# A change to a kernel

A Trainium2 kernel in raw Bass. Each change is traced through the code before it is run; then its result is given, and at the end why.

## The inputs

From the reference program:

~~~python
kernel_name = 'mk_adaln_attn_ffn_d1_seqx_r8_685fd6'
~~~

The reference program's inputs, by name, type and shape:

~~~text
x: float32 [128, 32, 256]
cond_2048: float32 [128, 256]
L0_cond_W_ih: float32 [256, 768]
L0_cond_W_hh: float32 [256, 768]
L0_cond_b_ih: float32 [768]
L0_cond_b_hh: float32 [768]
L0_attn_Wq: float32 [256, 256]
L0_attn_bq: float32 [256]
L0_attn_Wk: float32 [256, 256]
L0_attn_bk: float32 [256]
L0_attn_Wv: float32 [256, 256]
L0_attn_bv: float32 [256]
L0_attn_Wo: float32 [256, 256]
L0_attn_bo: float32 [256]
L0_cond2_coupling: float32 [256, 256]
L0_cond2_bias: float32 [256]
L0_ffn_w_gate: float32 [832, 256]
L0_ffn_w_up: float32 [832, 256]
L0_ffn_w_down: float32 [256, 832]
~~~

## The kernel

This version passes the check below. Parts that the changes do not touch are left out, as marked.

~~~python
import math
from contextlib import ExitStack
import concourse.bass as bass
from concourse import mybir
F32 = mybir.dt.float32
BF16 = mybir.dt.bfloat16
FP16 = mybir.dt.float16
F32R = mybir.dt.float32r
ALU = mybir.AluOpType
ACT = mybir.ActivationFunctionType
X = mybir.AxisListType.X
T = 32
B = 128
NI = 832
NK = 7
DT = 0.01
EPSILON = 0.08
ALPHA = 0.7
BETA = 0.8
CLAMP = 20.0
HALF = 1536.0
MAGIC = 12582912.0 + 0x6600
TINY = 1e-5
def bulk_units():
    first = [("gi", 0, m) for m in range(6)]
    at_step = []
    for t in range(T):
        n, i = divmod(t, 2)
        here = [("gi", n + 1, 3 * i + m) for m in range(3)] if n < 15 else []
        here += [("qk", n - 1, 2 * i + m) for m in range(2)] if n > 0 else []
        at_step.append(here)
    last = [("qk", 15, i) for i in range(4)]
    number = {u: i for i, u in enumerate(first + sum(at_step, []) + last)}
    return first, at_step, last, number
def build(nc, xT, condT, wih, whh, bih, bhh, wq, wk, wv, wo, bqkvo, coupT, cbias, wgT, wuT, wdT, out):
    c = DT / 2
    K1 = EPSILON * c
    A = K1 * BETA
    SH = ALPHA / BETA
    n2 = 1 - A + A * A
    n3 = 1 - 2 * A * n2
    U = 3 / K1
    kap = c * K1
    c4 = c / U
    decay = 1 - (A / 3) * (1 + 2 * (1 - A) + 2 * n2 + n3)
    p_of = (1 - A, n2, n3)
    horner = (decay / n3, n3 / (2 * n2), n2 / (1 - A), 2 * (1 - A))
    cube = (c / 3, c / 3, 2 * c / 3, c / 9)
    own = (3 + 3 / c, 3.0, 3.0, 3 + 3 / c)
    of_ps = (c4, c4, 2 * c4, c4 / 3)
    with ExitStack() as ctx:
        def sb(name, shape, dt=F32):
            return ctx.enter_context(nc.sbuf_tensor(name, shape, dt))
        def sem(name):
            return ctx.enter_context(nc.semaphore(name))
        PS = ctx.enter_context(nc.psum_tensor("PS", [128, 8, 512], F32))
        x_s = sb("x_s", [128, 2, T * B])
# ... lines 58 to 69 left out
        ident = sb("ident", [128, 128])
# ... lines 71 to 73 left out
        wmean = sb("wmean", [128, 4])
# ... lines 75 to 78 left out
        two = lambda a: a.rearrange("p (m n) -> p m n", m=2)
        raw = lambda a: a.bitcast(F32R)
        flat = lambda a: a.rearrange("p k n -> p (k n)")
        cm = lambda a, m: a[:, m * 128:(m + 1) * 128]
# ... lines 83 to 102 left out
        PR, PN, PZ = PS[:, 0, 0:256], PS[:, 1, 0:256], PS[:, 2, 0:256]
# ... lines 104 to 108 left out
        PT = [big[:, 2048 + 2048 * r:4096 + 2048 * r].rearrange("p (u n) -> p u n", u=16) for r in range(2)]
# ... lines 110 to 120 left out
        areas = [h_all[:, 2240:4096], h_all[:, 5888:8192], flat(q_s[:, :, :]), big[:, :]]
        def take(n):
            if pos[0] + n > areas[0].shape[1]:
                areas.pop(0)
                pos[0] = 0
            at = pos[0]
            pos[0] += n
            return areas[0][:, at:at + n]
        coupU = halves(take(512))
        id_s2, id_z2, id_z3 = (take(128) for _ in range(3))
        qn = [take(256) for _ in range(2)]
        pn = [take(256) for _ in range(2)]
        qs = [take(256) for _ in range(3)]
        th = take(256)
        w_ = take(256)
        u_ = [take(256) for _ in range(3)]
        W_ = [take(256) for _ in range(3)]
        v1, t1, v2, t2, t3, t4, qu = (take(256) for _ in range(7))
        qf = take(256)
        ob = [take(256) for _ in range(2)]
        sg, hN = take(NI), take(NI)
        hf = take(NK * 128)
        sm_ = take(32)
        mag = take(2)
        qiT = halves(take(128).bitcast(BF16))
        hqT = take(NK * 64).bitcast(BF16).rearrange("p (k n) -> p k n", k=NK)
        bfh = lambda bank, a, n: PS[:, bank, a:a + n // 2].bitcast(FP16)
        low = lambda a: a.bitcast(FP16).rearrange("p (n two) -> p n two", two=2)[:, :, 0]
        PQ, sqP = PS[:, 0:2, 0:128], PS[:, 4, 0:256]
        pg, po, ph = PS[:, 2:4, 0:416], PS[:, 5, 0:256], bfh(7, 0, NK * 128)
        pq, px, pqi = PS[:, 6, 0:256], PS[:, 6, 0:256], bfh(6, 256, 256)
        drive = k_s[:, 0, 1792:3840].rearrange("p (r k n) -> p r k n", r=2, k=2)
        I_at = lambda t: drive[:, t // 4 % 2, :, t % 4 * B:(t % 4 + 1) * B]
        x1n = [k_s[:, 1, 1792 + 256 * r:2048 + 256 * r] for r in range(2)]
        by416 = lambda a: a.rearrange("p (s n) -> p s n", s=2)
        q_at = lambda i, a, n=1: sm_[:, 4 * (i % 4) + a:4 * (i % 4) + a + n]
        h_at = lambda i, a, n=1: sm_[:, 16 + 4 * (i % 4) + a:16 + 4 * (i % 4) + a + n]
        pk = [min(128, NI - k * 128) for k in range(NK)]
        ld_wih = [sem(f"ld_wih{i}") for i in range(3)]
        ld_x0 = [sem("ld_x0a"), sem("ld_x0b")]
# ... lines 161 to 177 left out
        s_mx, s_sm, s_sum, s_ri, s_P, s_PT, s_F, s_add = (
            sem(n) for n in ("s_mx", "s_sm", "s_sum", "s_ri", "s_P", "s_PT", "s_F", "s_add"))
        s_wz, s_abs, s_wsum, s_wmean, s_wrec, s_wup, s_wlow, s_wq, s_wd = (
            sem(n) for n in ("s_wz", "s_abs", "s_wsum", "s_wmean", "s_wrec", "s_wup", "s_wlow", "s_wq", "s_wd"))
        s_q0, s_cb, s_mag, s_cp = sem("s_q0"), sem("s_cb"), sem("s_mag"), sem("s_cp")
        s_x1t, s_x1k, s_dr = sem("s_x1t"), sem("s_x1k"), sem("s_dr")
        s_th, s_sq, s_w, s_ps, s_next, s_seed = (sem(n) for n in ("s_th", "s_sq", "s_w", "s_ps", "s_next", "s_seed"))
        s_t3, s_t4, s_p, s_q = (sem(n) for n in ("s_t3", "s_t4", "s_p", "s_q"))
        s_pu, s_W = ([sem(f"{n}{i}") for i in range(3)] for n in ("s_pu", "s_W"))
        s_v1, s_t1, s_v2, s_t2 = (sem(n) for n in ("s_v1", "s_t1", "s_v2", "s_t2"))
        s_turnq, s_turnqi, s_gate, s_up, s_turnh, s_down = (
            sem(n) for n in ("s_turnq", "s_turnqi", "s_gate", "s_up", "s_turnh", "s_down"))
        s_red, s_inv1, s_s1, s_f1, s_hN, s_mxh, s_inv2, s_s2, s_f2, s_out = (
            sem(n) for n in ("s_red", "s_inv1", "s_s1", "s_f1", "s_hN", "s_mxh", "s_inv2", "s_s2", "s_f2", "s_out"))
        s_qf, s_qiT, s_sg, s_hf, s_hqT = (sem(n) for n in ("s_qf", "s_qiT", "s_sg", "s_hf", "s_hqT"))
        s_st = [sem("s_st0"), sem("s_st1")]
        first, at_step, last, number = bulk_units()
        numbered = {n: u for u, n in number.items()}
        def slot_free(e, u):
            if number[u] >= 5:
                kind, a, b = numbered[number[u] - 5]
                if kind == "gi":
                    e.wait_ge(s_gi, 6 * a + b + 1)
                else:
                    e.wait_ge(s_qk, 4 * a + b + 1)
# ... lines 203 to 241 left out
        def tensor(pe):
# ... lines 243 to 334 left out
            def weight_sum(w):
                pe.wait_ge(s_abs, w + 1)
                pe.matmul(PS[:, 7, w:w + 1], ones[:, :], wsum[:, w:w + 1], start=True, stop=True).then_inc(s_wsum, 1)
# ... lines 338 to 353 left out
            for i in range(10):
# ... lines 355 to 359 left out
                if i >= 2:
                    if i in (5, 6, 7):
                        pe.wait_ge(s_add, 2 * (i - 2))
                        weight_sum(i - 5)
                    project(i - 2, 0)
# ... lines 365 to 368 left out
                if 1 <= i < 8:
                    feats_of(i - 1)
            def add(m, w, x):
                return pe.matmul(PS[:, m, 0:128], w, x, start=False, stop=True, skip_group_check=True)
            def coupled(slot):
                pe.wait_ge(s_th, 2 * slot + 1)
                for m in range(2):
                    add(m, coupU[:, 0, m * 128:(m + 1) * 128], cm(th, 0))
                pe.wait_ge(s_th, 2 * slot + 2)
                for m in range(2):
                    add(m, coupU[:, 1, m * 128:(m + 1) * 128], cm(th, 1)).then_inc(s_ps, 1)
            pe.wait_ge(s_cp, 4)
            for t in range(T + 3):
                rk = t < T
                if 0 <= t - 1 < T:
                    i = t - 1
                    if i:
                        pe.wait_ge(s_qiT, i)
                    if i >= 2:
                        pe.wait_ge(s_x1k, i - 1)
                    for k in range(2):
                        pe.wait_ge(s_q, 2 * i + k + 1)
                        r = pe.transpose(cm(pq, k), cm(qn[t % 2], k), ident[:, :])
                    r.then_inc(s_turnq, 1)
                if rk:
                    pe.wait_ge(s_seed, 4 * t + 1)
                    coupled(4 * t)
                if 0 <= t - 3 < T:
                    i = t - 3
                    if i:
                        pe.wait_ge(s_hqT, i)
                    pe.wait_ge(s_hf, i + 1)
                    for k in range(NK):
                        r = pe.transpose(ph[:, k * 128:(k + 1) * 128], low(hf[:, k * 128:(k + 1) * 128]), identh[:, :])
# ... lines 403 to 412 left out
                    r.then_inc(s_up, 1)
                if rk:
                    pe.wait_ge(s_seed, 4 * t + 2)
                    coupled(4 * t + 1)
                if 0 <= t - 1 < T:
                    pe.wait_ge(s_qf, t)
                    for k in range(2):
                        r = pe.transpose(cm(pqi, k), low(cm(qf, k)), identh[:, :])
                    r.then_inc(s_turnqi, 1)
                if 0 <= t - 3 < T:
                    i = t - 3
                    if i:
                        pe.wait_ge(s_out, i)
                    else:
                        pe.wait_ge(s_wd, 2)
                    pe.wait_ge(s_hqT, i + 1)
                    for k in range(NK):
                        r = pe.matmul(po, hqT[0:pk[k], k, :], wd_q[0:pk[k], k, :], start=k == 0, stop=k == NK - 1)
                    r.then_inc(s_down, 1)
                if rk:
                    pe.wait_ge(s_seed, 4 * t + 3)
                    for m in range(2):
                        add(m, id_s2, cm(qs[0], m))
                    coupled(4 * t + 2)
                if 0 <= t - 2 < T:
                    pe.wait_ge(s_qiT, min(t, T))
                    for k in range(2):
                        r = pe.transpose(cm(px, k), x_s[:, k, (t - 2) * B:(t - 1) * B], ident[:, :])
                    r.then_inc(s_x1t, 1)
                if rk:
                    pe.wait_ge(s_seed, 4 * t + 4)
                    for m in range(2):
                        add(m, id_z2, cm(qs[0], m))
                    for m in range(2):
                        add(m, id_z3, cm(qs[1], m))
                    coupled(4 * t + 3)
                if 0 <= t - 1 < T:
                    i = t - 1
                    if i:
                        pe.wait_ge(s_hN, 2 * i)
                    else:
                        pe.wait_ge(s_wq, 1)
                    pe.wait_ge(s_qiT, i + 1)
                    for g in range(2):
                        for k in range(2):
# ... lines 458 to 460 left out
        def scalar(ac):
            def gi_out(u):
                kind, n, m = u
                if n == 0 and m == 0:
                    ac.wait_ge(s_bg, 2)
                ac.wait_ge(s_bulk, number[u] + 1)
                ac.activation(gi[:, n % 2, m, :], bulk_bank(u), ACT.Identity, bias=bg[:, m:m + 1]).then_inc(s_gi, 1)
            for u in first:
                gi_out(u)
# ... lines 470 to 485 left out
            def keep_values(i, hf):
                if i >= 2 and hf == 0:
                    ac.wait_ge(s_pv, i - 1)
                ac.wait_ge(s_Vp, 2 * i + hf + 1)
                ac.activation(Vs[i % 2][:, 2 * hf:2 * hf + 2, :].rearrange("p g n -> p (g n)"), PS[:, 4, :],
                              ACT.Copy).then_inc(s_V, 1)
            def keep_scores(i):
                if i:
                    ac.wait_ge(s_sm, i)
                else:
                    ac.wait_ge(s_hb, T)
                ac.wait_ge(s_S, i + 1)
                for r in quads:
                    o = ac.activation(Sc[r], banks[r, :, r], ACT.Copy, scale=0.5)
                o.then_inc(s_sc, 1)
            def keep_feats(i):
                four = lambda a, kk: a[:, kk, :].rearrange("p (g n) -> p g n", g=4)
                if 0 < i < 7:
                    ac.wait_ge(s_o, 2 * i)
                ac.wait_ge(s_pv, i + 1)
                for kk in range(2):
                    o = ac.activation(raw(four(f_hi[i], kk)), feats[:, :, kk, :], ACT.Identity,
                                      bias=ba[:, 2, kk:kk + 1])
                o.then_inc(s_fhi, 1)
            def weight_abs(w):
                ac.wait_ge(ld_wd if w == 2 else ld_w[w], 32 if w == 2 else 16)
                if w == 1:
                    ac.wait_ge(s_Vp, 8)
                if w == 2:
                    ac.wait_ge(s_wz, 1)
                    ac.wait_ge(s_Vp, 10)
                ac.activation(w_dst[w], w_src[w], ACT.Abs, accum_out=wsum[:, w:w + 1]).then_inc(s_abs, 1)
# ... lines 518 to 532 left out
            def drive_block(n, k):
                ac.activation(drive[:, n % 2, k, :], x_s[:, k, n * 512:(n + 1) * 512], ACT.Identity,
                              bias=cb[:, k:k + 1], scale=U).then_inc(s_dr, 1)
            def stage(slot):
                s = slot % 4
                src = qn[slot // 4 % 2] if s == 0 else qs[s - 1]
                for m in range(2):
                    if slot == 0:
                        ac.wait_ge(s_q0, 1)
                    elif s == 0:
                        ac.wait_ge(s_q, slot // 2 - 1 + m)
                    else:
                        ac.wait_ge(s_next, 2 * slot - 1 + m)
                    ac.activation(cm(th, m), cm(src, m), ACT.Tanh).then_inc(s_th, 1)
                ac.activation(sqP, src, ACT.Square, scale=math.sqrt(cube[s])).then_inc(s_sq, 1)
            ac.wait_ge(s_cb, 1)
            ac.wait_ge(s_add, 16)
            for k in range(2):
                drive_block(0, k)
            for t in range(T + 3):
                rk = t < T
                if rk:
                    stage(4 * t)
                if 0 <= t - 2 < T:
                    i = t - 2
                    ac.wait_ge(s_f1, i + 1)
                    ac.wait_ge(s_gate, i + 1)
                    ac.activation(by416(sg), pg, ACT.Silu, scale=q_at(i, 2)).then_inc(s_sg, 1)
                if rk:
                    stage(4 * t + 1)
                if 0 <= t - 1 < T:
                    i = t - 1
                    if i == 0:
                        ac.wait_ge(s_mag, 2)
                    ac.wait_ge(s_s1, i + 1)
                    ac.activation(qf, pq, ACT.Identity, scale=q_at(i, 1), bias=mag[:, 0:1]).then_inc(s_qf, 1)
                if 0 <= t - 3 < T:
                    ac.wait_ge(s_turnh, t - 2)
                    ac.activation(hqT, ph.rearrange("p (k n) -> p k n", k=NK), ACT.Copy, bias=-HALF).then_inc(s_hqT, 1)
                if rk:
                    stage(4 * t + 2)
                if 0 <= t - 1 < T:
                    ac.wait_ge(s_turnqi, t)
                    ac.activation(qiT, pqi.rearrange("p (k n) -> p k n", k=2), ACT.Copy, bias=-HALF).then_inc(s_qiT, 1)
                n, k = divmod(t + 3, 4)
                if k < 2 and n < 8:
                    if n >= 2:
                        ac.wait_ge(s_W[2], 4 * n - 4)
                    drive_block(n, k)
                if rk:
                    stage(4 * t + 3)
                if 0 <= t - 2 < T:
                    i = t - 2
                    if i >= 2:
                        ac.wait_ge(s_out, i - 1)
                    ac.wait_ge(s_x1t, i + 1)
                    ac.activation(x1n[i % 2], px, ACT.Copy).then_inc(s_x1k, 1)
                    ac.wait_ge(s_s2, i + 1)
                    ac.activation(hf[:, 0:NI], hN, ACT.Identity, scale=h_at(i, 1), bias=mag[:, 0:1]).then_inc(s_hf, 1)
        def vector(ve):
            ve.wait_ge(ld_b, 32)
            ve.tensor_tensor(bg[:, 0:4], bi[:, 0:4], bh[:, 0:4], ALU.add).then_inc(s_bg, 1)
            ve.tensor_copy(bg[:, 4:6], bi[:, 4:6]).then_inc(s_bg, 1)
            for i in range(3):
                ve.wait_ge(ld_wih[i], 16)
            ve.tensor_copy(raw(wih_hi), wih_s).then_inc(s_wih, 1)
            ve.wait_ge(ld_x0[1], 32)
            ve.tensor_copy(raw(x_hi[1]), x_s[:, :, 256:512]).then_inc(s_x1, 1)
            ve.wait_ge(s_x1, 1)
            ve.tensor_tensor(raw(x_lo[1]), x_s[:, :, 256:512], x_hi[1], ALU.subtract).then_inc(s_x1, 1)
            ve.wait_ge(s_wih, 1)
            ve.tensor_tensor(raw(wih_lo), wih_s, wih_hi, ALU.subtract).then_inc(s_wih, 1)
            ve.wait_ge(ld_wqk, 32)
            ve.tensor_copy(raw(wqk_hi), wqk_s).then_inc(s_wqk, 1)
            ve.wait_ge(s_wqk, 1)
            ve.tensor_tensor(raw(wqk_lo), wqk_s, wqk_hi, ALU.subtract).then_inc(s_wqk, 1)
            def qk_out(u):
                kind, j, i = u
                w, m = divmod(i, 2)
                dst = (q_s, k_s)[w][:, m, :].rearrange("p (b t) -> p t b", t=T)[:, 2 * j:2 * j + 2, :]
                if j == 0 and i == 0:
                    ve.wait_ge(ld_ba, 16)
                ve.wait_ge(s_bulk, number[u] + 1)
                ve.tensor_scalar(dst, bulk_bank(u).rearrange("p (t b) -> p t b", t=2), ba[:, w, m:m + 1], None,
                                 ALU.add).then_inc(s_qk, 1)
            for t in range(T):
                n, col = t // 2, t % 2 * B
# ... lines 620 to 674 left out
            def maximum(i):
                ve.wait_ge(s_sc, i + 1)
                ve.tensor_reduce(mx, Sc, X, ALU.max).then_inc(s_mx, 1)
                if i:
                    ve.wait_ge(s_e, i)
                ve.wait_ge(s_mx, i + 1)
                ve.tensor_tensor(Sm, Sc, bc(mx), ALU.subtract).then_inc(s_sm, 1)
            def normal(i):
                ve.wait_ge(s_e, i + 1)
                ve.tensor_reduce(sm, Ee, X, ALU.add).then_inc(s_sum, 1)
                ve.wait_ge(s_sum, i + 1)
                ve.reciprocal(ri, sm).then_inc(s_ri, 1)
                ve.wait_ge(s_ri, i + 1)
                ve.tensor_tensor(Pn, Ee, bc(ri), ALU.mult).then_inc(s_P, 1)
# ... lines 689 to 697 left out
            def keep_feats(i):
                four = lambda a, kk: a[:, kk, :].rearrange("p (g n) -> p g n", g=4)
                ve.wait_ge(s_fhi, i + 1)
                for kk in range(2):
                    o = ve.scalar_tensor_tensor(raw(four(f_lo[i], kk)), feats[:, :, kk, :], ba[:, 2, kk:kk + 1],
                                                four(f_hi[i], kk), ALU.add, ALU.subtract)
                o.then_inc(s_F, 1)
            def residual(i, m):
                xd = x_s[:, m, :].rearrange("p (t b) -> p t b", b=B)[:, :, 16 * i:16 * i + 16]
                ve.wait_ge(s_o, 2 * i + m + 1)
                ve.scalar_tensor_tensor(xd, PS[:, out_bank(i, m), :].rearrange("p (b t) -> p t b", t=T),
                                        ba[:, 3, m:m + 1], xd, ALU.add, ALU.add).then_inc(s_add, 1)
            def weight_mean(w):
                ve.wait_ge(s_wsum, w + 1)
                ve.tensor_scalar(wmean[:, w:w + 1], PS[:, 7, w:w + 1], 1.0 / (NI * 256), TINY, ALU.mult,
                                 ALU.max).then_inc(s_wmean, 1)
            def weight_scale(w):
                ve.wait_ge(s_wmean, w + 1)
                ve.reciprocal(wscale[:, w:w + 1], wmean[:, w:w + 1]).then_inc(s_wrec, 1)
                ve.wait_ge(s_wrec, w + 1)
                ve.tensor_scalar(w_dst[w], w_src[w], wscale[:, w:w + 1], 0.5, ALU.mult, ALU.is_gt).then_inc(s_wup, 1)
            def weight_lower(w):
                ve.wait_ge(s_wup, w + 1)
                ve.tensor_scalar(w_src[w], w_src[w], wscale[:, w:w + 1], -0.5, ALU.mult, ALU.is_lt).then_inc(s_wlow, 1)
            def weight_half(at):
                ve.wait_ge(s_wlow, 3)
                ve.tensor_tensor(w_dst[2][:, at:at + 896], w_dst[2][:, at:at + 896], w_src[2][:, at:at + 896],
                                 ALU.subtract).then_inc(s_wd, 1)
            for i in range(10):
                if i == 9:
# ... lines 728 to 730 left out
                    ve.tensor_copy(qn[0], condf)
                    ve.tensor_scalar(pn[0], condf, SH, U, ALU.subtract, ALU.mult).then_inc(s_q0, 1)
                    ve.wait_ge(ld_cb, 16)
                    ve.tensor_scalar(cb[:, :], cb[:, :], SH, U, ALU.subtract, ALU.mult).then_inc(s_cb, 1)
                if i == 8:
                    keep_feats(7)
# ... lines 737 to 761 left out
            ve.wait_ge(s_pv, 8)
            ve.memset(mag, MAGIC).then_inc(s_mag, 1)
            ve.memset(hf[:, NI:NK * 128], MAGIC).then_inc(s_mag, 1)
            def seed(slot):
                t, s = divmod(slot, 4)
                q, p = qn[t % 2], pn[t % 2]
                if s == 0:
                    if t:
                        ve.wait_ge(s_p, t)
                    else:
                        ve.wait_ge(s_add, 16)
                    ve.wait_ge(s_dr, 2 * (t // 4) + 2)
                    if t:
                        ve.wait_ge(s_next, 2 * slot)
                    ve.tensor_tensor(PQ, I_at(t), two(p), ALU.subtract).then_inc(s_seed, 1)
                else:
                    k = ((1 - kap) / c4, (1 + 2 * A * kap) / (2 * c4), -(1 + 2 * A * A * kap) / c4)[s - 1]
                    ve.wait_ge(s_W[s - 1], t + 1)
                    ve.wait_ge(s_next, 2 * slot)
                    ve.scalar_tensor_tensor(PQ, two(q), k, two(W_[s - 1]), ALU.mult, ALU.add).then_inc(s_seed, 1)
            def cubic(slot, src):
                s = slot % 4
                ve.wait_ge(s_sq, slot + 1)
                ve.scalar_tensor_tensor(w_, sqP, cube[s] * own[s], src, ALU.subtract, ALU.mult).then_inc(s_w, 1)
            def nexts(slot, dst):
                ve.wait_ge(s_w, slot + 1)
                for m in range(2):
                    ve.wait_ge(s_ps, 2 * slot + m + 1)
                    ve.scalar_tensor_tensor(cm(dst, m), PS[:, m, 0:128], of_ps[slot % 4], cm(w_, m), ALU.mult,
                                            ALU.subtract).then_inc(s_next, 1)
            for t in range(T + 3):
                q = qn[t % 2]
                rk = t < T
                if rk:
                    seed(4 * t)
                if 0 <= t - 1 < T:
                    i = t - 1
                    ve.wait_ge(s_turnq, i + 1)
                    ve.tensor_reduce(q_at(i, 0), pq, X, ALU.max, apply_absolute_value=True).then_inc(s_red, 1)
                    ve.wait_ge(s_red, i + 1)
                    ve.tensor_scalar(q_at(i, 0), q_at(i, 0), TINY, 1.0 / 127.0, ALU.max, ALU.mult).then_inc(s_inv1, 1)
                    ve.wait_ge(s_inv1, i + 1)
                    ve.reciprocal(q_at(i, 1), q_at(i, 0)).then_inc(s_s1, 1)
                    ve.tensor_scalar(q_at(i, 2, 2), wmean[:, 0:2], q_at(i, 0), None, ALU.mult).then_inc(s_f1, 1)
                if rk:
                    cubic(4 * t, q)
                    nexts(4 * t, qs[0])
                if rk:
                    seed(4 * t + 1)
                if t == 0:
                    weight_scale(2)
                if 0 <= t - 2 < T:
                    i = t - 2
                    if i:
                        ve.wait_ge(s_hf, i)
                    ve.wait_ge(s_up, i + 1)
                    for g in range(2):
                        at = slice(g * 416, (g + 1) * 416)
                        ve.scalar_tensor_tensor(hN[:, at], pg[:, g], q_at(i, 3), sg[:, at], ALU.mult,
                                                ALU.mult).then_inc(s_hN, 1)
                if rk:
                    cubic(4 * t + 1, qs[0])
                    nexts(4 * t + 1, qs[1])
                if rk:
                    seed(4 * t + 2)
                if t == 0:
                    weight_lower(2)
                if t < T - 1:
                    ve.wait_ge(s_t2, t + 1)
                    ve.scalar_tensor_tensor(t3, t2, horner[2], qs[1], ALU.mult, ALU.add).then_inc(s_t3, 1)
                if 0 <= t - 2 < T:
                    i = t - 2
                    ve.wait_ge(s_hN, 2 * i + 2)
                    ve.tensor_reduce(h_at(i, 0), hN, X, ALU.max, apply_absolute_value=True).then_inc(s_mxh, 1)
                if rk:
                    cubic(4 * t + 2, qs[1])
                    nexts(4 * t + 2, qs[2])
                if rk:
                    seed(4 * t + 3)
                if 0 <= t - 2 < T:
                    i = t - 2
                    ve.wait_ge(s_mxh, i + 1)
                    ve.tensor_scalar(h_at(i, 0), h_at(i, 0), TINY, 1.0 / 127.0, ALU.max, ALU.mult).then_inc(s_inv2, 1)
                    ve.wait_ge(s_inv2, i + 1)
                    ve.reciprocal(h_at(i, 1), h_at(i, 0)).then_inc(s_s2, 1)
                    ve.tensor_scalar(h_at(i, 2), wmean[:, 2:3], h_at(i, 0), None, ALU.mult).then_inc(s_f2, 1)
                if t == 0:
                    weight_half(0)
                if t < T - 1:
                    ve.wait_ge(s_t3, t + 1)
                    ve.wait_ge(s_next, 8 * t + 6)
                    ve.scalar_tensor_tensor(t4, t3, horner[3], qs[2], ALU.mult, ALU.add).then_inc(s_t4, 1)
                    ve.wait_ge(s_t4, t + 1)
                    ve.tensor_scalar(pn[(t + 1) % 2], t4, (CLAMP - SH) * U, (-CLAMP - SH) * U, ALU.min,
                                     ALU.max).then_inc(s_p, 1)
                if 0 <= t - 3 < T:
                    i = t - 3
                    if i >= 2:
                        ve.wait_ge(s_st[i % 2], 16 * (i // 2))
                    ve.wait_ge(s_f2, i + 1)
                    ve.wait_ge(s_x1k, i + 1)
                    ve.wait_ge(s_down, i + 1)
                    ve.scalar_tensor_tensor(ob[i % 2], po, h_at(i, 2), x1n[i % 2], ALU.mult,
                                            ALU.add).then_inc(s_out, 1)
                if rk:
                    cubic(4 * t + 3, qs[2])
                    nexts(4 * t + 3, qu)
                    for m in range(2):
                        ve.wait_ge(s_next, 8 * t + 7 + m)
                        ve.tensor_scalar(cm(qn[(t + 1) % 2], m), cm(qu, m), CLAMP, -CLAMP, ALU.min,
                                         ALU.max).then_inc(s_q, 1)
                if t == 0:
                    weight_half(896)
        def gpsimd(po_):
            po_.memset(ones[:, :], 1.0).then_inc(s_const, 1)
            po_.memset(ident[:, :], 0.0).then_inc(s_const, 1)
            po_.wait_ge(s_const, 2)
            po_.affine_select(out=ident[:, :], in_=ident[:, :], compare_op=ALU.not_equal, fill=1.0, base=0,
                              pattern=[[-1, 128]], channel_multiplier=1).then_inc(s_const, 1)
            po_.wait_ge(s_const, 3)
            po_.tensor_copy(identh[:, :], ident[:, :]).then_inc(s_const, 1)
            for t in range(T):
                n, col = t // 2, t % 2 * B
# ... lines 885 to 888 left out
                if t < T - 1:
                    po_.wait_ge(s_hi, t + 1)
                    po_.tensor_tensor(raw(lo), hn, hi, ALU.subtract).then_inc(s_hlo, 1)
                if n < 14:
                    at = (n + 2) * 256 + col
                    po_.wait_ge(s_xhi, t + 1)
                    po_.tensor_tensor(raw(x_lo[n % 2][:, :, col:col + B]), x_s[:, :, at:at + B],
                                      x_hi[n % 2][:, :, col:col + B], ALU.subtract).then_inc(s_xlo, 1)
            po_.wait_ge(s_qk, 64)
            po_.wait_ge(s_hb, T)
            for r in range(2):
                po_.memset(PT[r][:, :, :], 0.0).then_inc(s_zero, 1)
            for i in range(9):
                if i < 7:
# ... lines 903 to 906 left out
                    po_.wait_ge(s_vhi, i + 1)
                    po_.tensor_tensor(raw(lo), src, hi, ALU.subtract).then_inc(s_split, 1)
                if i == 6:
                    po_.wait_ge(s_wlow, 1)
                    po_.tensor_tensor(w_dst[0], w_dst[0], w_src[0], ALU.subtract).then_inc(s_wq, 1)
                if i == 8:
                    po_.wait_ge(ld_coup, 16)
                    po_.wait_ge(s_Vp, 16)
                    po_.tensor_scalar(coupU, coup, U, 0.0, ALU.mult, ALU.add).then_inc(s_cp, 1)
                    for dst, f in ((id_s2, -kap / c4), (id_z2, (1 + 2 * A * kap) / c4), (id_z3, (2 - 2 * kap) / c4)):
                        po_.tensor_scalar(dst, ident[:, :], f, 0.0, ALU.mult, ALU.add).then_inc(s_cp, 1)
                    po_.wait_ge(s_wlow, 2)
                    po_.tensor_tensor(w_dst[1], w_dst[1], w_src[1], ALU.subtract).then_inc(s_wq, 1)
            for t in range(T):
                q, p = qn[t % 2], pn[t % 2]
                if t:
                    po_.wait_ge(s_p, t)
                else:
                    po_.wait_ge(s_q0, 1)
                for u, done, f in zip(u_, s_pu, p_of):
                    po_.tensor_scalar(u, p, -f, 0.0, ALU.mult, ALU.add).then_inc(done, 1)
                po_.wait_ge(s_dr, 2 * (t // 4) + 2)
                for u, W, have, done in zip(u_, W_, s_pu, s_W):
                    po_.wait_ge(have, t + 1)
                    po_.tensor_tensor(two(W), two(u), I_at(t), ALU.add).then_inc(done, 1)
                if t < T - 1:
                    po_.tensor_scalar(v1, p, horner[0], 0.0, ALU.mult, ALU.add).then_inc(s_v1, 1)
                    if t:
                        po_.wait_ge(s_q, 2 * t)
                    po_.wait_ge(s_v1, t + 1)
                    po_.tensor_tensor(t1, v1, q, ALU.add).then_inc(s_t1, 1)
                    po_.wait_ge(s_t1, t + 1)
                    po_.tensor_scalar(v2, t1, horner[1], 0.0, ALU.mult, ALU.add).then_inc(s_v2, 1)
                    po_.wait_ge(s_v2, t + 1)
                    po_.wait_ge(s_next, 8 * t + 2)
                    po_.tensor_tensor(t2, v2, qs[0], ALU.add).then_inc(s_t2, 1)
        block = ctx.enter_context(nc.Block())
        block.tensor(tensor)
        block.scalar(scalar)
# ... lines 946 to 948 left out
def kernel(x, cond_2048, L0_cond_W_ih, L0_cond_W_hh, L0_cond_b_ih, L0_cond_b_hh, L0_attn_Wq, L0_attn_bq,
# ... lines 950 to 955 left out
    def cols(b):
        return np.asarray(b).reshape(-1, 128).T
# ... lines 958 to 970 left out
    args = [nc.dram_tensor(k, v.shape, mb.dt.from_np(v.dtype), kind="ExternalInput").ap() for k, v in arrays.items()]
    out = nc.dram_tensor("out", (128, 32, 256), mb.dt.float32, kind="ExternalOutput").ap()
# ... lines 973 to 976 left out
~~~

## The check

Each version is built for the chip and then run in the instruction-level simulator with its race detector on. The run must end, and the outputs must be finite and agree with the reference within bounds. A version can fail by a data race, a semaphore race, a deadlock, NaN or inf, wrong values, a read of memory that it has not written, or a refusal by the build. The simulator fills memory that was never written with NaN and refuses most reads of bytes that still belong to an earlier tile.

## Change 1, to the kernel above

~~~diff
--- before.py
+++ after.py
@@ -127,20 +127,19 @@
             pos[0] += n
             return areas[0][:, at:at + n]
         coupU = halves(take(512))
-        id_s2, id_z2, id_z3 = (take(128) for _ in range(3))
+        id_q1, id_s2, id_z3 = (take(128) for _ in range(3))
         qn = [take(256) for _ in range(2)]
         pn = [take(256) for _ in range(2)]
         qs = [take(256) for _ in range(3)]
         th = take(256)
         w_ = take(256)
-        u_ = [take(256) for _ in range(3)]
-        W_ = [take(256) for _ in range(3)]
-        v1, t1, v2, t2, t3, t4, qu = (take(256) for _ in range(7))
+        u3, uz, W3, WZ, dq, t1, t2, t3, t4 = (take(256) for _ in range(9))
         qf = take(256)
         ob = [take(256) for _ in range(2)]
         sg, hN = take(NI), take(NI)
         hf = take(NK * 128)
-        sm_ = take(32)
+        sm_ = take(64)
+        wvec = take(8)
         mag = take(2)
         qiT = halves(take(128).bitcast(BF16))
         hqT = take(NK * 64).bitcast(BF16).rearrange("p (k n) -> p k n", k=NK)
@@ -148,13 +147,14 @@
         low = lambda a: a.bitcast(FP16).rearrange("p (n two) -> p n two", two=2)[:, :, 0]
         PQ, sqP = PS[:, 0:2, 0:128], PS[:, 4, 0:256]
         pg, po, ph = PS[:, 2:4, 0:416], PS[:, 5, 0:256], bfh(7, 0, NK * 128)
-        pq, px, pqi = PS[:, 6, 0:256], PS[:, 6, 0:256], bfh(6, 256, 256)
+        pq, px, pqi = PS[:, 6, 0:256], PS[:, 5, 256:512], bfh(6, 256, 256)
         drive = k_s[:, 0, 1792:3840].rearrange("p (r k n) -> p r k n", r=2, k=2)
         I_at = lambda t: drive[:, t // 4 % 2, :, t % 4 * B:(t % 4 + 1) * B]
         x1n = [k_s[:, 1, 1792 + 256 * r:2048 + 256 * r] for r in range(2)]
         by416 = lambda a: a.rearrange("p (s n) -> p s n", s=2)
-        q_at = lambda i, a, n=1: sm_[:, 4 * (i % 4) + a:4 * (i % 4) + a + n]
-        h_at = lambda i, a, n=1: sm_[:, 16 + 4 * (i % 4) + a:16 + 4 * (i % 4) + a + n]
+        q_at = lambda i, a, n=1: sm_[:, 8 * (i % 4) + a:8 * (i % 4) + a + n]
+        h_at = lambda i, a, n=1: sm_[:, 32 + 8 * (i % 4) + a:32 + 8 * (i % 4) + a + n]
+        wide = lambda a, n: a.broadcast_to([128, n])
         pk = [min(128, NI - k * 128) for k in range(NK)]
         ld_wih = [sem(f"ld_wih{i}") for i in range(3)]
         ld_x0 = [sem("ld_x0a"), sem("ld_x0b")]
@@ -183,12 +183,12 @@
         s_x1t, s_x1k, s_dr = sem("s_x1t"), sem("s_x1k"), sem("s_dr")
         s_th, s_sq, s_w, s_ps, s_next, s_seed = (sem(n) for n in ("s_th", "s_sq", "s_w", "s_ps", "s_next", "s_seed"))
         s_t3, s_t4, s_p, s_q = (sem(n) for n in ("s_t3", "s_t4", "s_p", "s_q"))
-        s_pu, s_W = ([sem(f"{n}{i}") for i in range(3)] for n in ("s_pu", "s_W"))
-        s_v1, s_t1, s_v2, s_t2 = (sem(n) for n in ("s_v1", "s_t1", "s_v2", "s_t2"))
+        s_u3, s_uz, s_W3, s_WZ, s_dq, s_t1, s_t2 = (
+            sem(n) for n in ("s_u3", "s_uz", "s_W3", "s_WZ", "s_dq", "s_t1", "s_t2"))
         s_turnq, s_turnqi, s_gate, s_up, s_turnh, s_down = (
             sem(n) for n in ("s_turnq", "s_turnqi", "s_gate", "s_up", "s_turnh", "s_down"))
-        s_red, s_inv1, s_s1, s_f1, s_hN, s_mxh, s_inv2, s_s2, s_f2, s_out = (
-            sem(n) for n in ("s_red", "s_inv1", "s_s1", "s_f1", "s_hN", "s_mxh", "s_inv2", "s_s2", "s_f2", "s_out"))
+        s_red, s_tq, s_s1, s_hN, s_mxh, s_thh, s_s2, s_osc, s_out, s_wvec = (
+            sem(n) for n in ("s_red", "s_tq", "s_s1", "s_hN", "s_mxh", "s_thh", "s_s2", "s_osc", "s_out", "s_wvec"))
         s_qf, s_qiT, s_sg, s_hf, s_hqT = (sem(n) for n in ("s_qf", "s_qiT", "s_sg", "s_hf", "s_hqT"))
         s_st = [sem("s_st0"), sem("s_st1")]
         first, at_step, last, number = bulk_units()
@@ -378,14 +378,12 @@
                 for m in range(2):
                     add(m, coupU[:, 1, m * 128:(m + 1) * 128], cm(th, 1)).then_inc(s_ps, 1)
             pe.wait_ge(s_cp, 4)
-            for t in range(T + 3):
+            for t in range(T + 4):
                 rk = t < T
                 if 0 <= t - 1 < T:
                     i = t - 1
                     if i:
                         pe.wait_ge(s_qiT, i)
-                    if i >= 2:
-                        pe.wait_ge(s_x1k, i - 1)
                     for k in range(2):
                         pe.wait_ge(s_q, 2 * i + k + 1)
                         r = pe.transpose(cm(pq, k), cm(qn[t % 2], k), ident[:, :])
@@ -413,6 +411,8 @@
                     r.then_inc(s_up, 1)
                 if rk:
                     pe.wait_ge(s_seed, 4 * t + 2)
+                    for m in range(2):
+                        add(m, id_q1, cm(qn[t % 2], m))
                     coupled(4 * t + 1)
                 if 0 <= t - 1 < T:
                     pe.wait_ge(s_qf, t)
@@ -422,7 +422,8 @@
                 if 0 <= t - 3 < T:
                     i = t - 3
                     if i:
-                        pe.wait_ge(s_out, i)
+                        pe.wait_ge(s_osc, i)
+                        pe.wait_ge(s_x1k, i)
                     else:
                         pe.wait_ge(s_wd, 2)
                     pe.wait_ge(s_hqT, i + 1)
@@ -435,14 +436,16 @@
                         add(m, id_s2, cm(qs[0], m))
                     coupled(4 * t + 2)
                 if 0 <= t - 2 < T:
-                    pe.wait_ge(s_qiT, min(t, T))
+                    i = t - 2
+                    if i == 0:
+                        pe.wait_ge(s_add, 16)
+                    else:
+                        pe.wait_ge(s_x1k, i)
                     for k in range(2):
-                        r = pe.transpose(cm(px, k), x_s[:, k, (t - 2) * B:(t - 1) * B], ident[:, :])
+                        r = pe.transpose(cm(px, k), x_s[:, k, i * B:(i + 1) * B], ident[:, :])
                     r.then_inc(s_x1t, 1)
                 if rk:
                     pe.wait_ge(s_seed, 4 * t + 4)
-                    for m in range(2):
-                        add(m, id_z2, cm(qs[0], m))
                     for m in range(2):
                         add(m, id_z3, cm(qs[1], m))
                     coupled(4 * t + 3)
@@ -549,15 +552,21 @@
             ac.wait_ge(s_add, 16)
             for k in range(2):
                 drive_block(0, k)
-            for t in range(T + 3):
+            for t in range(T + 4):
                 rk = t < T
                 if rk:
                     stage(4 * t)
                 if 0 <= t - 2 < T:
                     i = t - 2
-                    ac.wait_ge(s_f1, i + 1)
+                    ac.wait_ge(s_tq, i + 1)
                     ac.wait_ge(s_gate, i + 1)
                     ac.activation(by416(sg), pg, ACT.Silu, scale=q_at(i, 2)).then_inc(s_sg, 1)
+                if 0 <= t - 4 < T:
+                    i = t - 4
+                    if i >= 2:
+                        ac.wait_ge(s_st[i % 2], 16 * (i // 2))
+                    ac.wait_ge(s_down, i + 1)
+                    ac.activation(ob[i % 2], po, ACT.Copy, scale=h_at(i, 2)).then_inc(s_osc, 1)
                 if rk:
                     stage(4 * t + 1)
                 if 0 <= t - 1 < T:
@@ -565,7 +574,7 @@
                     if i == 0:
                         ac.wait_ge(s_mag, 2)
                     ac.wait_ge(s_s1, i + 1)
-                    ac.activation(qf, pq, ACT.Identity, scale=q_at(i, 1), bias=mag[:, 0:1]).then_inc(s_qf, 1)
+                    ac.activation(qf, pq, ACT.Identity, scale=q_at(i, 4), bias=mag[:, 0:1]).then_inc(s_qf, 1)
                 if 0 <= t - 3 < T:
                     ac.wait_ge(s_turnh, t - 2)
                     ac.activation(hqT, ph.rearrange("p (k n) -> p k n", k=NK), ACT.Copy, bias=-HALF).then_inc(s_hqT, 1)
@@ -574,21 +583,25 @@
                 if 0 <= t - 1 < T:
                     ac.wait_ge(s_turnqi, t)
                     ac.activation(qiT, pqi.rearrange("p (k n) -> p k n", k=2), ACT.Copy, bias=-HALF).then_inc(s_qiT, 1)
+                if 0 <= t - 3 < T:
+                    i = t - 3
+                    if i >= 2:
+                        ac.wait_ge(s_out, i - 1)
+                    ac.wait_ge(s_x1t, i + 1)
+                    ac.wait_ge(s_down, i + 1)
+                    ac.activation(x1n[i % 2], px, ACT.Copy).then_inc(s_x1k, 1)
                 n, k = divmod(t + 3, 4)
                 if k < 2 and n < 8:
                     if n >= 2:
-                        ac.wait_ge(s_W[2], 4 * n - 4)
+                        ac.wait_ge(s_seed, 16 * (n - 1) - 3)
+                        ac.wait_ge(s_WZ, 4 * n - 4)
                     drive_block(n, k)
                 if rk:
                     stage(4 * t + 3)
                 if 0 <= t - 2 < T:
                     i = t - 2
-                    if i >= 2:
-                        ac.wait_ge(s_out, i - 1)
-                    ac.wait_ge(s_x1t, i + 1)
-                    ac.activation(x1n[i % 2], px, ACT.Copy).then_inc(s_x1k, 1)
                     ac.wait_ge(s_s2, i + 1)
-                    ac.activation(hf[:, 0:NI], hN, ACT.Identity, scale=h_at(i, 1), bias=mag[:, 0:1]).then_inc(s_hf, 1)
+                    ac.activation(hf[:, 0:NI], hN, ACT.Identity, scale=h_at(i, 4), bias=mag[:, 0:1]).then_inc(s_hf, 1)
         def vector(ve):
             ve.wait_ge(ld_b, 32)
             ve.tensor_tensor(bg[:, 0:4], bi[:, 0:4], bh[:, 0:4], ALU.add).then_inc(s_bg, 1)
@@ -762,23 +775,32 @@
             ve.wait_ge(s_pv, 8)
             ve.memset(mag, MAGIC).then_inc(s_mag, 1)
             ve.memset(hf[:, NI:NK * 128], MAGIC).then_inc(s_mag, 1)
-            def seed(slot):
-                t, s = divmod(slot, 4)
-                q, p = qn[t % 2], pn[t % 2]
-                if s == 0:
-                    if t:
-                        ve.wait_ge(s_p, t)
-                    else:
-                        ve.wait_ge(s_add, 16)
-                    ve.wait_ge(s_dr, 2 * (t // 4) + 2)
-                    if t:
-                        ve.wait_ge(s_next, 2 * slot)
-                    ve.tensor_tensor(PQ, I_at(t), two(p), ALU.subtract).then_inc(s_seed, 1)
+            ve.wait_ge(s_wmean, 3)
+            ve.memset(wvec, 1.0 / 127.0).then_inc(s_wvec, 1)
+            ve.wait_ge(s_wvec, 1)
+            ve.tensor_scalar(wvec[:, 1:3], wmean[:, 0:2], 1.0 / 127.0, None, ALU.mult).then_inc(s_wvec, 1)
+            ve.tensor_scalar(wvec[:, 4:5], wmean[:, 2:3], 1.0 / 127.0, None, ALU.mult).then_inc(s_wvec, 1)
+            def seed_1(t):
+                if t:
+                    ve.wait_ge(s_p, t)
+                    ve.wait_ge(s_next, 8 * t)
                 else:
-                    k = ((1 - kap) / c4, (1 + 2 * A * kap) / (2 * c4), -(1 + 2 * A * A * kap) / c4)[s - 1]
-                    ve.wait_ge(s_W[s - 1], t + 1)
-                    ve.wait_ge(s_next, 2 * slot)
-                    ve.scalar_tensor_tensor(PQ, two(q), k, two(W_[s - 1]), ALU.mult, ALU.add).then_inc(s_seed, 1)
+                    ve.wait_ge(s_add, 16)
+                ve.wait_ge(s_dr, 2 * (t // 4) + 2)
+                ve.tensor_tensor(PQ, I_at(t), two(pn[t % 2]), ALU.subtract).then_inc(s_seed, 1)
+            def seed_2(t):
+                ve.wait_ge(s_next, 8 * t + 2)
+                ve.scalar_tensor_tensor(PQ, two(pn[t % 2]), -(1 - A), I_at(t), ALU.mult, ALU.add).then_inc(s_seed, 1)
+            def seed_3(t):
+                ve.wait_ge(s_W3, t + 1)
+                ve.wait_ge(s_next, 8 * t + 4)
+                ve.scalar_tensor_tensor(PQ, two(qn[t % 2]), (1 + 2 * A * kap) / (2 * c4), two(W3), ALU.mult,
+                                        ALU.add).then_inc(s_seed, 1)
+            def seed_4(t):
+                ve.wait_ge(s_dq, t + 1)
+                ve.wait_ge(s_WZ, t + 1)
+                ve.wait_ge(s_next, 8 * t + 6)
+                ve.scalar_tensor_tensor(PQ, two(dq), 1 / c4, two(WZ), ALU.mult, ALU.add).then_inc(s_seed, 1)
             def cubic(slot, src):
                 s = slot % 4
                 ve.wait_ge(s_sq, slot + 1)
@@ -787,27 +809,38 @@
                 ve.wait_ge(s_w, slot + 1)
                 for m in range(2):
                     ve.wait_ge(s_ps, 2 * slot + m + 1)
-                    ve.scalar_tensor_tensor(cm(dst, m), PS[:, m, 0:128], of_ps[slot % 4], cm(w_, m), ALU.mult,
+                    ve.scalar_tensor_tensor(dst(m), PS[:, m, 0:128], of_ps[slot % 4], cm(w_, m), ALU.mult,
                                             ALU.subtract).then_inc(s_next, 1)
-            for t in range(T + 3):
+            for t in range(T + 4):
                 q = qn[t % 2]
                 rk = t < T
                 if rk:
-                    seed(4 * t)
+                    seed_1(t)
+                if t < T - 1:
+                    if t:
+                        ve.wait_ge(s_q, 2 * t)
+                    else:
+                        ve.wait_ge(s_q0, 1)
+                    ve.scalar_tensor_tensor(t1, pn[t % 2], horner[0], q, ALU.mult, ALU.add).then_inc(s_t1, 1)
                 if 0 <= t - 1 < T:
                     i = t - 1
                     ve.wait_ge(s_turnq, i + 1)
                     ve.tensor_reduce(q_at(i, 0), pq, X, ALU.max, apply_absolute_value=True).then_inc(s_red, 1)
-                    ve.wait_ge(s_red, i + 1)
-                    ve.tensor_scalar(q_at(i, 0), q_at(i, 0), TINY, 1.0 / 127.0, ALU.max, ALU.mult).then_inc(s_inv1, 1)
-                    ve.wait_ge(s_inv1, i + 1)
-                    ve.reciprocal(q_at(i, 1), q_at(i, 0)).then_inc(s_s1, 1)
-                    ve.tensor_scalar(q_at(i, 2, 2), wmean[:, 0:2], q_at(i, 0), None, ALU.mult).then_inc(s_f1, 1)
                 if rk:
                     cubic(4 * t, q)
-                    nexts(4 * t, qs[0])
-                if rk:
-                    seed(4 * t + 1)
+                if 0 <= t - 1 < T:
+                    ve.wait_ge(s_red, t)
+                    if t == 1:
+                        ve.wait_ge(s_wvec, 3)
+                    ve.scalar_tensor_tensor(q_at(i, 1, 3), wide(q_at(i, 0), 3), TINY, wvec[:, 0:3], ALU.max,
+                                            ALU.mult).then_inc(s_tq, 1)
+                if rk:
+                    nexts(4 * t, lambda m: cm(qs[0], m))
+                if 0 <= t - 1 < T:
+                    ve.wait_ge(s_tq, t)
+                    ve.reciprocal(q_at(t - 1, 4), q_at(t - 1, 1)).then_inc(s_s1, 1)
+                if rk:
+                    seed_2(t)
                 if t == 0:
                     weight_scale(2)
                 if 0 <= t - 2 < T:
@@ -821,54 +854,50 @@
                                                 ALU.mult).then_inc(s_hN, 1)
                 if rk:
                     cubic(4 * t + 1, qs[0])
-                    nexts(4 * t + 1, qs[1])
-                if rk:
-                    seed(4 * t + 2)
+                    nexts(4 * t + 1, lambda m: cm(qs[1], m))
+                if t < T - 1:
+                    ve.wait_ge(s_t1, t + 1)
+                    ve.wait_ge(s_next, 8 * t + 2)
+                    ve.scalar_tensor_tensor(t2, t1, horner[1], qs[0], ALU.mult, ALU.add).then_inc(s_t2, 1)
+                if rk:
+                    seed_3(t)
                 if t == 0:
                     weight_lower(2)
-                if t < T - 1:
-                    ve.wait_ge(s_t2, t + 1)
-                    ve.scalar_tensor_tensor(t3, t2, horner[2], qs[1], ALU.mult, ALU.add).then_inc(s_t3, 1)
                 if 0 <= t - 2 < T:
                     i = t - 2
                     ve.wait_ge(s_hN, 2 * i + 2)
                     ve.tensor_reduce(h_at(i, 0), hN, X, ALU.max, apply_absolute_value=True).then_inc(s_mxh, 1)
                 if rk:
                     cubic(4 * t + 2, qs[1])
-                    nexts(4 * t + 2, qs[2])
-                if rk:
-                    seed(4 * t + 3)
                 if 0 <= t - 2 < T:
-                    i = t - 2
                     ve.wait_ge(s_mxh, i + 1)
-                    ve.tensor_scalar(h_at(i, 0), h_at(i, 0), TINY, 1.0 / 127.0, ALU.max, ALU.mult).then_inc(s_inv2, 1)
-                    ve.wait_ge(s_inv2, i + 1)
-                    ve.reciprocal(h_at(i, 1), h_at(i, 0)).then_inc(s_s2, 1)
-                    ve.tensor_scalar(h_at(i, 2), wmean[:, 2:3], h_at(i, 0), None, ALU.mult).then_inc(s_f2, 1)
+                    ve.scalar_tensor_tensor(h_at(i, 1, 2), wide(h_at(i, 0), 2), TINY, wvec[:, 3:5], ALU.max,
+                                            ALU.mult).then_inc(s_thh, 1)
+                if rk:
+                    nexts(4 * t + 2, lambda m: cm(qs[2], m))
+                if 0 <= t - 2 < T:
+                    ve.wait_ge(s_thh, i + 1)
+                    ve.reciprocal(h_at(i, 4), h_at(i, 1)).then_inc(s_s2, 1)
+                if rk:
+                    seed_4(t)
                 if t == 0:
                     weight_half(0)
                 if t < T - 1:
+                    ve.wait_ge(s_t2, t + 1)
+                    ve.wait_ge(s_next, 8 * t + 4)
+                    ve.scalar_tensor_tensor(t3, t2, horner[2], qs[1], ALU.mult, ALU.add).then_inc(s_t3, 1)
                     ve.wait_ge(s_t3, t + 1)
                     ve.wait_ge(s_next, 8 * t + 6)
                     ve.scalar_tensor_tensor(t4, t3, horner[3], qs[2], ALU.mult, ALU.add).then_inc(s_t4, 1)
                     ve.wait_ge(s_t4, t + 1)
                     ve.tensor_scalar(pn[(t + 1) % 2], t4, (CLAMP - SH) * U, (-CLAMP - SH) * U, ALU.min,
                                      ALU.max).then_inc(s_p, 1)
-                if 0 <= t - 3 < T:
-                    i = t - 3
-                    if i >= 2:
-                        ve.wait_ge(s_st[i % 2], 16 * (i // 2))
-                    ve.wait_ge(s_f2, i + 1)
-                    ve.wait_ge(s_x1k, i + 1)
-                    ve.wait_ge(s_down, i + 1)
-                    ve.scalar_tensor_tensor(ob[i % 2], po, h_at(i, 2), x1n[i % 2], ALU.mult,
-                                            ALU.add).then_inc(s_out, 1)
                 if rk:
                     cubic(4 * t + 3, qs[2])
-                    nexts(4 * t + 3, qu)
+                    nexts(4 * t + 3, lambda m: PS[:, m, 128:256])
                     for m in range(2):
                         ve.wait_ge(s_next, 8 * t + 7 + m)
-                        ve.tensor_scalar(cm(qn[(t + 1) % 2], m), cm(qu, m), CLAMP, -CLAMP, ALU.min,
+                        ve.tensor_scalar(cm(qn[(t + 1) % 2], m), PS[:, m, 128:256], CLAMP, -CLAMP, ALU.min,
                                          ALU.max).then_inc(s_q, 1)
                 if t == 0:
                     weight_half(896)
@@ -913,33 +942,33 @@
                     po_.wait_ge(ld_coup, 16)
                     po_.wait_ge(s_Vp, 16)
                     po_.tensor_scalar(coupU, coup, U, 0.0, ALU.mult, ALU.add).then_inc(s_cp, 1)
-                    for dst, f in ((id_s2, -kap / c4), (id_z2, (1 + 2 * A * kap) / c4), (id_z3, (2 - 2 * kap) / c4)):
+                    for dst, f in ((id_q1, (1 - kap) / c4), (id_s2, -kap / c4), (id_z3, (2 - 2 * kap) / c4)):
                         po_.tensor_scalar(dst, ident[:, :], f, 0.0, ALU.mult, ALU.add).then_inc(s_cp, 1)
                     po_.wait_ge(s_wlow, 2)
                     po_.tensor_tensor(w_dst[1], w_dst[1], w_src[1], ALU.subtract).then_inc(s_wq, 1)
-            for t in range(T):
-                q, p = qn[t % 2], pn[t % 2]
-                if t:
-                    po_.wait_ge(s_p, t)
-                else:
-                    po_.wait_ge(s_q0, 1)
-                for u, done, f in zip(u_, s_pu, p_of):
-                    po_.tensor_scalar(u, p, -f, 0.0, ALU.mult, ALU.add).then_inc(done, 1)
-                po_.wait_ge(s_dr, 2 * (t // 4) + 2)
-                for u, W, have, done in zip(u_, W_, s_pu, s_W):
-                    po_.wait_ge(have, t + 1)
-                    po_.tensor_tensor(two(W), two(u), I_at(t), ALU.add).then_inc(done, 1)
-                if t < T - 1:
-                    po_.tensor_scalar(v1, p, horner[0], 0.0, ALU.mult, ALU.add).then_inc(s_v1, 1)
+            for t in range(T + 4):
+                p = pn[t % 2]
+                if t < T:
                     if t:
-                        po_.wait_ge(s_q, 2 * t)
-                    po_.wait_ge(s_v1, t + 1)
-                    po_.tensor_tensor(t1, v1, q, ALU.add).then_inc(s_t1, 1)
-                    po_.wait_ge(s_t1, t + 1)
-                    po_.tensor_scalar(v2, t1, horner[1], 0.0, ALU.mult, ALU.add).then_inc(s_v2, 1)
-                    po_.wait_ge(s_v2, t + 1)
-                    po_.wait_ge(s_next, 8 * t + 2)
-                    po_.tensor_tensor(t2, v2, qs[0], ALU.add).then_inc(s_t2, 1)
+                        po_.wait_ge(s_p, t)
+                    else:
+                        po_.wait_ge(s_q0, 1)
+                    po_.tensor_scalar(u3, p, -n2, 0.0, ALU.mult, ALU.add).then_inc(s_u3, 1)
+                    po_.wait_ge(s_t1 if t < T - 1 else s_seed, t + 1 if t < T - 1 else 4 * t + 1)
+                    po_.wait_ge(s_dr, 2 * (t // 4) + 2)
+                    po_.wait_ge(s_u3, t + 1)
+                    po_.tensor_tensor(two(W3), two(u3), I_at(t), ALU.add).then_inc(s_W3, 1)
+                    po_.tensor_scalar(uz, p, -n3, 0.0, ALU.mult, ALU.add).then_inc(s_uz, 1)
+                    po_.wait_ge(s_seed, 4 * t + 2)
+                    po_.wait_ge(s_uz, t + 1)
+                    po_.tensor_tensor(two(WZ), two(uz), I_at(t), ALU.add).then_inc(s_WZ, 1)
+                    po_.tensor_tensor(dq, qs[0], qn[t % 2], ALU.subtract).then_inc(s_dq, 1)
+                    po_.wait_ge(s_seed, 4 * t + 3)
+                if 0 <= t - 4 < T:
+                    i = t - 4
+                    po_.wait_ge(s_x1k, i + 1)
+                    po_.wait_ge(s_osc, i + 1)
+                    po_.tensor_tensor(ob[i % 2], ob[i % 2], x1n[i % 2], ALU.add).then_inc(s_out, 1)
         block = ctx.enter_context(nc.Block())
         block.tensor(tensor)
         block.scalar(scalar)
~~~

### Trace

1. The hunks in order.
- Allocation: `id_q1` replaces `id_z2`; `u3, uz, W3, WZ, dq, t1..t4` replace thirteen tiles; `sm_` grows to 64; `wvec` is new.
- `px` moves to bank 5, columns 256:512, beside `po`; `q_at`/`h_at` take stride 8; `wide` is new.
- Semaphores are renamed; `s_osc`, `s_tq`, `s_thh`, `s_wvec`, `s_dq` are new.
- PE: T+4 trips; the `s_x1k` wait leaves the `pq` transpose; slot 1 adds `id_q1`; `po` waits on `s_osc`, `s_x1k`; `px` waits on `s_x1k`; `id_z2` goes.
- ACT: `ob` is scaled from `po` at t-4; the `x1n` copy moves to t-3; `drive_block` gets new waits; scales read column 4.
- DVE: `wvec` setup, four seeds, `t1`/`t2` taken from GpSimd, the last `nexts` written to `PS[:, m, 128:256]`, the `ob` instruction removed.
- GpSimd: `W3`, `WZ`, `dq`, and the `ob += x1n` add.

2. Does `dq` read `qs[0]` after DVE wrote it? The writer is `nexts(4 * t, lambda m: cm(qs[0], m))`, raising `s_next` to 8t+1, 8t+2. `seed_2` begins with `ve.wait_ge(s_next, 8 * t + 2)` and raises `s_seed` to 4t+2. GpSimd runs `po_.wait_ge(s_seed, 4 * t + 2)` before `dq` is issued: 2 at t=0, 66 at t=16, 126 at t=31. `qn[t % 2]` is complete too: `t1` waits `s_q >= 2t` for t<31, and at t=31 the `qs[0]` chain passes through `stage(124)`, which waits `s_q` 61, 62. The next overwrite of `dq` follows `s_p >= t+1`; `seed_4(t)` is complete before `s_seed` 4t+6 through `s_next >= 8t+10`. These lines order both directions.

3. `W3` and `WZ`. `seed_3(t)` waits `s_W3 >= t+1`, `seed_4(t)` waits `s_WZ` and `s_dq`. `W3(t+1)` waits `s_t1 >= t+2`; `t1(t+1)` waits `s_q >= 2t+2`, which depends on slot 4t+3 of PE, hence on `s_seed` 4t+4. At t=31 the wait is `s_seed >= 125`. Both earlier reads are finished before the rewrite. `drive_block(2, 0)` waits `s_seed >= 13` and `s_WZ >= 4` at t=5 after `stage(22)`, which waits `s_next` 43, so `seed_2(3)` is long complete.

4. Bank 5, `po` against `px`. The Trainium skill, "PSUM — Partial Sum Buffer", states that two engines in one bank and quadrant collide even on disjoint columns, and that matmuls complete in program order. PE trip t writes `po(t-3)`, then `px(t-2)`. ACT reads `po(t-4)` early in trip t and `px(t-3)` later in trip t.
- `po(i)` waits `s_osc >= i` and `s_x1k >= i`: the reads of `po(i-1)` and `px(i-1)` are done.
- The copy of `px(i)` waits `s_x1t >= i+1` and `s_down >= i+1`: `po(i)` is written. `px(i+1)` waits `s_x1k >= i+1`, so it follows that copy.
- The ACT read of `po(i)` sits in trip i+4; its printed waits are `s_st` and `s_down >= i+1`. PE writes `px(i+1)` in trip i+3, after `po(i)`. Does anything order the two? ACT trip i+4 first runs `stage(4t)`, waiting `s_q >= 2t-1`, raised after `nexts(4(t-1)+3)`, which waits `s_ps` from `coupled(4(t-1)+3)`, issued on PE after `px(i+1)`. For t ≤ 31 the chain closes it.
- t=32 (i=28): no stage, but Silu(30) waits `s_gate >= 31`. The matmuls that raise `s_gate` stand in left-out lines; the visible block at the end of trip 31 has i=30 and lies after `px(29)`.
- t=33 (i=29): Silu(31) waits `s_gate >= 32`, the block at the end of trip 32, after `px(30)`.
- t=34 (i=30): the rival write is `px(31)` in PE trip 33, waiting `s_x1k >= 31`. In trip 34 there is no stage and no Silu, since t-2 = 32. ACT's preceding instructions are the copy of `px(30)`, which raises `s_x1k` to 31 and releases `px(31)`, then `hf(31)`, waiting `s_s2 >= 32`. `s_s2` 32 depends on `s_hN`, hence `s_up >= 32`; the `s_up` increment stands in trip 33 above `po(30)` and `px(31)`. The read of `po(30)` then waits `s_st[0] >= 240` and `s_down >= 31`. The store behind `s_st` is left out; by its index it belongs to `ob(28)`, whose add needs only `s_osc`, `s_x1k >= 29`. ACT's wait `s_x1t >= 32` comes only later in trip 34.
No printed line orders the PE transposes into `PS[:, 5, 256:512]` for i=31 against the ACT read of `PS[:, 5, 0:256]` for i=30: same bank, all four quadrants. In time, `px(31)` needs only the copy, while the `po(30)` read sits behind `hf(31)`, so overlap is possible rather than certain.

5. Banks 0 and 1. The last `nexts` reads `PS[:, m, 0:128]` and writes `PS[:, m, 128:256]` in fp32, one PSUM input, legal. The m=0 access waits `s_ps >= 2*slot+1`, raised by the final matmul into bank 0; the remaining one targets bank 1. The clamp waits `s_next >= 8t+7+m`. PE's next write waits `s_seed >= 4t+5`, raised by `seed_1(t+1)`, which waits `s_next >= 8t+8` but not `s_q`. The clamps precede it on the DVE queue, and `coupled` also waits `s_th` 8t+9, from a tanh waiting `s_q >= 2t+1`; the m=1 clamp (`s_q` 2t+2) reads bank 1 while `add(1, ..., cm(th, 0))` has only that weaker wait plus the seed behind it in FIFO order. The Trainium skill does not say that FIFO order is completion order; a second, weaker suspicion stays.

6. Bank 6. The removed `s_x1k` wait guarded `px`, which has left. `pq(i)` keeps `s_qiT >= i`; `pqi` keeps `s_qf`. DVE's reduce precedes `s_s1`, which `qf` waits on. Closed.

7. Arithmetic. Slot 1: old seed `q(1-kap)/c4 + I - (1-A)p`; new seed `I - (1-A)p` plus `id_q1` matmul. Equal. Slot 3: old `-(1+2A²kap)/c4·q + (1+2A·kap)/c4·qs0`; new `(qs0-q)/c4`. With A = 3.2e-4 and kap = 2e-6 the dropped terms are about 1e-9 relative. `wvec` = [1, wm0, wm1, 1, wm2]/127 gives `q_at` 1..3 and `h_at` 1..2 the old values; reciprocals land in column 4, where ACT reads. The setup waits `s_wmean >= 3`, and t=1 waits `s_wvec >= 3`.

8. Deadlock? PE `px(i)` waits on the ACT copy in the same trip, which follows `stage(4t+2)` (needs `coupled(4t+1)`), `qiT` and `s_down`, all issued earlier on PE. `s_out >= i-1` comes from GpSimd trip t-1. `s_osc` for `po(t-3)` comes early in ACT trip t. No cycle appears. `ob(i)` rewrite waits `s_st`; `h_at(i)` is rewritten in DVE trip i+6, after the read in trip i+4.

9. Weighing. Values, counts and space hold. The missing order between `px(31)` and the read of `po(30)` in bank 5 is present in the wait graph on every schedule, though whether the accesses overlap depends on timing. The clamp against the bank 1 matmul ranks second. The forecast is a data race as a PSUM bank conflict in the tail; a pass remains plausible if the two accesses fall apart in time.

Verdict before the run: it fails with a data race (chance of passing: 42 in 100).

### Result

The version failed with a data race.

~~~text
PsumBankConflict: PSUM bank conflict (core 0): Activation READ(PS) and the earlier PE WRITE(PS) both use PSUM bank 5, partitions 0-31, and nothing orders them: the earlier instruction is PE instruction #3461 and engine Activation is only synchronized with PE instructions through #3459.
Prior Instruction I-4763 :  PE Matmult out=[dt.float32@PS_set+2944:[[4096, 128], [1, 128]]] in=[dt.float32@ident_set:[[128, 128], [1, 128]], dt.float32@x_s_set+8064:[[8192, 128], [1, 128]]] start_tensor_calc=True stop_tensor_calc=True is_transpose=True tile_size=(128, 128) tile_position=(0, 0)  update:S[s_x1t]++1
Current Instruction I-6659 : ACT Activation wait:S[s_down]>=31 out=[dt.float32@q_s_set+1792:[[8192, 128], [1, 256]]] in=[dt.float32@PS_set+2560:[[4096, 128], [1, 256]], 0, dt.float32@q_s_set+4914:[[8192, 128], [1, 1]], 0] func=ActivationFunctionType.Copy  update:S[s_osc]++1
~~~

## Trying a fix

Step 4 found this. The message's PE write, `s_x1t` update into `PS_set+2944`, is the `k=1` transpose of `px(31)`; ACT's read of `PS_set+2560` after `s_down>=31` is `po(30)`. The scaled read needs an explicit wait on the transposes of `px(i + 1)`, capped at T.

~~~diff
--- before.py
+++ after.py
@@ -567,4 +567,5 @@
                         ac.wait_ge(s_st[i % 2], 16 * (i // 2))
                     ac.wait_ge(s_down, i + 1)
+                    ac.wait_ge(s_x1t, min(i + 2, T))
                     ac.activation(ob[i % 2], po, ACT.Copy, scale=h_at(i, 2)).then_inc(s_osc, 1)
                 if rk:
~~~

For i=30 the wait is `s_x1t >= 32`, raised by the last transpose of `px(31)`. The next bank 5 write, `po(31)`, waits `s_osc >= 31`. No cycle arises: `px(i + 1)` waits `s_x1k >= i + 1`, which ACT raised one trip earlier. For i=31 the cap keeps the count reachable. Later `s_x1t` increments follow a `po` that waits for this read. A fault hidden in the short remaining tail, or in left-out lines, is the main risk. Chance of passing: 88 in 100.

The patched version passed the check.

The run confirms that the added wait closes the bank 5 pair and that T + 4 trips still end; the patched version was not run on a chip. It is a cure: at i=30 it asks for the last `px(31)` transpose, and the whole change stays. What it gives up is any overlap of that read with those transposes, which the bank rule forbids anyway. Returning `px` to bank 6 with its old `s_x1k` wait alone would not mend it. The copy of `px(t-3)` now follows `stage(4 * t + 2)` in ACT trip t, and while `rk` holds that stage needs `coupled(4 * t + 1)`, which PE issues only after the `pq` transpose that would be waiting for the copy.

## Why change 1 failed

The rule comes from the Trainium skill, "PSUM — Partial Sum Buffer": two engines that access one bank and quadrant at the same time collide even on disjoint columns. The checker reports a missing order whether or not the accesses overlap in time. Before the change, `px` lay in bank 6 and the loop used bank 5 for `po` alone. On a chip (not run) an overlap would raise `PSUM_COLLISION` and could corrupt `ob`.

The trace in hindsight. Step 4 decided it: run to t=34, it named the pair that the message reports.

The result settles step 9's doubt, "a pass remains plausible if the two accesses fall apart in time": the message objects because "nothing orders them". It also shows that the left-out store behind `s_st` supplies no order here. Step 5 was wrong about the clamp: it said that the bank 1 matmul has only the wait behind the tanh and the seed. At the start of PE trip t+1 the `pq` transposes run `pe.wait_ge(s_q, 2 * i + k + 1)` with i = t, so PE has waited for `s_q` 2t+1 and 2t+2, which both clamps raise, before it issues `coupled(4 * (t + 1))`. Its second suspicion therefore falls on the printed code.

Step 4 rested on left-out lines for the `s_gate` increment at t=32 and 33 and for the trip in which `s_up` reaches 32, and guessed `ob(28)` for `s_st`. Step 9's "space" had no step behind it; the build accepted the kernel.

To carry over. When a change moves a PSUM tile into a bank that another tile uses, check every engine's accesses, reads and writes alike, against every other engine's accesses to that bank in the same quadrant, disjoint columns included. Run the tail trips of a skewed loop by hand, where guards such as `if rk:` drop the waits that gave the order indirectly.
